# A change to a kernel

A Trainium2 kernel in raw Bass. Each change is traced through the code before it is run; then its result is given, and at the end why.

## The inputs

From the reference program:

~~~python
kernel_name = 'mk_recurrent_d1_jaxref_r8_9edaf7'
_drawn_inputs = setup_inputs
def setup_inputs(seed: int=0):
    np.random.seed(seed)
    _w = jnp.asarray
    def _L0_attn_setup():
        import jax, jax.numpy as jnp
        import numpy as np
        import math
        B, S, D = (1, 256, 512)
        H, KV, HD = (32, 8, 128)
        GROUPS = H // KV
        SYS_LEN, IMG_LEN = (35, 72)
        ENH, SUP = (1.5, 0.5)
        ROPE_BASE = 10000.0
        def _rope_cos_sin(seq_len, dtype):
            inv_freq = 1.0 / ROPE_BASE ** (jnp.arange(0, HD, 2, dtype=jnp.float32) / HD)
            pos = jnp.arange(seq_len, dtype=jnp.float32)
            freqs = pos[:, None] * inv_freq[None, :]
            emb = jnp.concatenate([freqs, freqs], axis=-1)
            return (jnp.cos(emb).astype(dtype), jnp.sin(emb).astype(dtype))
        def _rotate_half(x):
            x1, x2 = (x[..., :HD // 2], x[..., HD // 2:])
            return jnp.concatenate([-x2, x1], axis=-1)
        key = jax.random.key(seed)
        ks = jax.random.split(key, 5)
        scale = 0.02
        return {'hidden_states': jax.random.normal(ks[0], (B, S, D), dtype=jnp.float32), 'wq': jax.random.normal(ks[1], (H * HD, D), dtype=jnp.float32) * scale, 'wk': jax.random.normal(ks[2], (KV * HD, D), dtype=jnp.float32) * scale, 'wv': jax.random.normal(ks[3], (KV * HD, D), dtype=jnp.float32) * scale, 'wo': jax.random.normal(ks[4], (D, H * HD), dtype=jnp.float32) * scale}
    _L0_attn_in = _L0_attn_setup()
    def _L0_ffn_setup():
        import jax, jax.numpy as jnp
        import numpy as np
        LORA_SCALE = 16.0 / jnp.sqrt(16.0)
        TOP_K = 2
        key = jax.random.key(seed)
        k1, k2, k3, k4 = jax.random.split(key, 4)
        B_, S, D, O, E, R = (4, 256, 512, 512, 4, 16)
        x = jax.random.normal(k1, (B_, S, D), dtype=jnp.float32)
        router_w = jax.random.normal(k2, (E, D), dtype=jnp.float32) * 0.02
        A = jax.random.normal(k3, (E, R, D), dtype=jnp.float32) * 0.02
        B = jax.random.normal(k4, (O,), dtype=jnp.float32)
        B = jax.random.normal(k4, (E, O, R), dtype=jnp.float32) * 0.02
        return {'x': x, 'router_w': router_w, 'A': A, 'B': B}
    _L0_ffn_in = _L0_ffn_setup()
    _d = {'L0_attn_hidden_states': _L0_attn_in['hidden_states'], 'L0_attn_wq': _L0_attn_in['wq'], 'L0_attn_wk': _L0_attn_in['wk'], 'L0_attn_wv': _L0_attn_in['wv'], 'L0_attn_wo': _L0_attn_in['wo'], 'L0_ffn_router_w': _L0_ffn_in['router_w'], 'L0_ffn_A': _L0_ffn_in['A'], 'L0_ffn_B': _L0_ffn_in['B']}
    _x0 = _d['L0_attn_hidden_states']
    _d['L0_attn_hidden_states'] = jax.random.normal(jax.random.fold_in(jax.random.key(seed), 1), (8, 256, 512), dtype=_x0.dtype)
    del _x0
    return _d
def setup_inputs(seed=0):
    import zlib
    import numpy as np
    out = dict(_drawn_inputs(seed))
    spreads = {}
    factors = {'L0_attn_wq': 8.0,
     'L0_attn_wk': 8.0,
     'L0_attn_wv': 8.0,
     'L0_attn_wo': 8.0,
     'L0_ffn_router_w': 8.0,
     'L0_ffn_A': 8.0,
     'L0_ffn_B': 8.0}
    for name, (base, spread) in spreads.items():
        noise = np.random.default_rng([zlib.crc32(name.encode()), seed]).standard_normal(out[name].shape)
        drawn = base * np.exp(spread * noise) if base else spread * noise
        out[name] = jnp.asarray(drawn.astype(out[name].dtype))
    for name, factor in factors.items():
        out[name] = (out[name] * factor).astype(out[name].dtype)
    return out
~~~

## The kernel

This version passes the check below. Parts that the changes do not touch are left out, as marked.

~~~python
from contextlib import ExitStack
import numpy as np
import concourse.bass as bass
from concourse import mybir
F32 = mybir.dt.float32
F32R = mybir.dt.float32r
ALU = mybir.AluOpType
ACT = mybir.ActivationFunctionType
AX = mybir.AxisListType
P = 128
BATCHES, SEQ, DM = 8, 256, 512
HEADS, KV_HEADS, HD = 32, 8, 128
GROUP = HEADS // KV_HEADS
EXPERTS, RANK = 4, 16
# ... lines 15 to 18 left out
TOKENS = BATCHES * SEQ
TILES = TOKENS // P
BLOCK = 2 * SEQ
BLOCKS = TOKENS // BLOCK
BLOCK_TILES = BLOCK // P
UNITS = KV_HEADS * BLOCKS
# ... lines 25 to 28 left out
WK, WQ, WV, WO = 0, 1, 5, 6
CHUNKS = 10
AR = EXPERTS * RANK + EXPERTS
ER = EXPERTS * RANK
T_COSQ, T_SINQ, T_COSK, T_SINK, T_MASK, T_RATIO, T_IDENT = 0, 256, 512, 768, 1024, 1280, 1408
# ... lines 34 to 40 stand in the diff
LAST = UNITS - 1
def loop(eng, first, end, body):
    with eng.Fori(first, end) as i:
        body(i)
def build(nc, x, w_seq, a_r, b_t, tables, out):
# ... lines 46 to 49 left out
    with ctx:
# ... lines 51 to 86 left out
        v_hi = sb("v_hi", [P, BLOCK_TILES, HD], F32R)
        v_lo = sb("v_lo", [P, BLOCK_TILES, HD], F32R)
# ... lines 89 to 92 left out
        v_T = sb("v_T", [P, BLOCK])
# ... lines 94 to 107 left out
        ident = tab[:, T_IDENT:T_IDENT + P]
        bank_a = pb("bank_a", [P, 512])
        bank_b = pb("bank_b", [P, 512])
        pair = [pb("pair0", [P, 2, 512]), pb("pair1", [P, 2, 512])]
        pv_ps = pb("pv_ps", [P, 512])
        o_ps = pb("o_ps", [P, 512])
# ... lines 114 to 132 left out
        xlo_done = sem("xlo_done")
# ... lines 134 to 147 left out
        proj_done = [sem(f"proj_done_{k}") for k in KINDS + ["v"]]
# ... lines 149 to 151 left out
        cos_done = [sem(f"cos_done_{k}") for k in KINDS]
        sum_done = [sem(f"sum_done_{k}") for k in KINDS]
        qhi_done = [sem(f"qhi_done_{k}") for k in KINDS]
        q_ready = [sem(f"q_ready_{k}") for k in KINDS]
        vT_done = sem("vT_done")
        vhi_done = sem("vhi_done")
        v_ready = sem("v_ready")
# ... lines 159 to 165 left out
        probs_ready = sem("probs_ready")
        pT_ps = sem("pT_ps")
        pThi_done = sem("pThi_done")
        pT_ready = sem("pT_ready")
        pv_done = sem("pv_done")
        attnhi_done = sem("attnhi_done")
        attn_ready = sem("attn_ready")
        o_done = sem("o_done")
        y_added = sem("y_added")
# ... lines 175 to 178 left out
        X_FIRST = 2 * BLOCK_TILES
        SIDE_X = TILES - X_FIRST
        THROUGH = ("x", "ar", "mt", "gt", "d")
        steps = [("x", t) for t in range(X_FIRST, TILES)]
        for b in range(BLOCKS):
            steps += [("ar", b), ("mt", b)]
# ... lines 185 to 201 stand in the diff
            if uses > SIDE_X:
                eng.wait_ge(side_out, uses - SIDE_X)
            elif uses:
                eng.wait_ge(xlo_done, X_FIRST + uses)
        silu_at = {i: before + 1 - SIDE_X for what, i, before in side_plan.values() if what == "d"}
        last_d = max(at for at, (what, _, _) in side_plan.items() if what == "d")
# ... lines 208 to 210 left out
        def is_unit(u, n):
            return isinstance(u, int) and u == n
        def value(eng, v):
            return v if isinstance(v, int) else eng.snap(v)
# ... lines 215 to 221 stand in the diff
                sp.dma_start(x_sb[:, t, :], x_t[t, :, :]).then_inc(x0_in[t], 16)
            for c in range(len(landing)):
                sp.dma_start(landing[c], w_seq[c, :, :]).then_inc(land_in[c], 16)
            for b in range(1, BLOCKS):
# ... lines 226 to 231 left out
            def load_chunk(g, c):
                before = (c - 2) % CHUNKS
# ... lines 234 to 269 left out
        def _(pool):
# ... lines 271 to 274 left out
            def inverse_std(b, t=None):
                s = slice(BLOCK_TILES * b, BLOCK_TILES * (b + 1)) if t is None else slice(t, t + 1)
                n = BLOCK_TILES if t is None else 1
                pool.wait_ge(vareps_done, BLOCK_TILES + b if t is None else t + 1)
                nc.gpsimd.tensor_tensor(rstd[:, s], meanvar[:, s, 1], minus_half[:, 0:n], ALU.pow).then_inc(rstd_done, 1)
# ... lines 280 to 287 left out
            def first_low(c):
                pool.wait_ge(whi_done, c + 1)
                nc.gpsimd.tensor_tensor(w_lo[:, c, :], landing[c], w_hi[:, c, :].bitcast(F32), ALU.subtract)\
                    .then_inc(w_ready[c], 1)
# ... lines 292 to 297 left out
            def add_residual(t, s):
                y = y_sum[:, t, :]
                pool.wait_ge(y_gated, t + 1)
                nc.gpsimd.tensor_tensor(y, y, xg[s][0], ALU.add).then_inc(y_final, 1)
            for t in range(BLOCK_TILES):
                inverse_std(0, t)
            for c in range(WQ + 2):
                first_low(c)
            inverse_std(1)
# ... lines 307 to 377 stand in the diff
                    mm = nc.tensor.matmul(dst, w(a, c), xs[:, c, bass.ds(x0, BLOCK)], start=(c == 0 and n == 0),
                                          stop=(c == DC - 1 and n == 2))
            return mm
        def turn_x(t, bank):
            nc.tensor.wait_ge(norm_done, t + 1)
            for c in range(DC):
                mm = nc.tensor.transpose(bank[:, c * P:(c + 1) * P], x_sb[:, t, c * P:(c + 1) * P], ident)
            mm.then_inc(xpose_done, 1)
        def pe_side(u, j, p):
            side = side_at(u, j, p)
            if side is None:
                return
            pe = nc.tensor
# ... lines 391 to 397 stand in the diff
            t0 = BLOCK_TILES * i
            if what == "x":
                if before == 0:
                    pe.wait_ge(xlo_done, X_FIRST)
# ... lines 402 to 407 left out
            elif what == "mt":
                for t in range(BLOCK_TILES):
                    mm = nc.tensor.transpose(o_ps[:, AR * t:AR * (t + 1)], mid_T[:, t * P:(t + 1) * P],
                                             ident[0:AR, 0:AR])
                mm.then_inc(side_ps, 1)
            elif what == "gt":
# ... lines 414 to 416 left out
                for t in range(BLOCK_TILES):
                    mm = nc.tensor.transpose(o_ps[0:ER, t * P:(t + 1) * P], mid[:, t0 + t, 0:ER], ident)
                mm.then_inc(side_ps, 1)
# ... lines 420 to 423 left out
        def project(kind, bank, chunk, x0, weights):
            nc.tensor.wait_ge(w_ready[chunk], weights)
            three_pass(bank[:, :], lambda w, c: (w_hi, w_lo)[w][:, chunk, c * P:(c + 1) * P], x0)\
# ... lines 427 to 433 stand in the diff
            k0, k1 = slice(SEQ * b, SEQ * b + P), slice(SEQ * b, SEQ * b + SEQ)
            late = slice(SEQ * b + P, SEQ * b + SEQ)
            for h in range(2):
# ... lines 437 to 440 left out
                for n, (a, k) in enumerate(((q_hi, k_hi), (q_hi, k_lo), (q_lo, k_hi))):
                    mm = nc.tensor.matmul(ps[:, h, 2 * P:], a[:, head, late], k[:, k1], start=(n == 0), stop=(n == 2))
            mm.then_inc(scores_done, 1)
        def turn_probs(j):
            ps = pair[j % 2]
            for h in range(2):
                for s in range(ROWS // P):
                    mm = nc.tensor.transpose(ps[:, h, s * P:(s + 1) * P], probs[:, j % 2, h, s * P:(s + 1) * P], ident)
            mm.then_inc(pT_ps, 1)
        def prob_value(j):
# ... lines 451 to 454 left out
            for i, (dst, v, kb, p, c) in enumerate(parts):
                mm = nc.tensor.matmul(dst, v[:, 2 * b + kb, :], p[:, :, c:c + (P if kb else SEQ)], start=(i == 0), stop=(i == 5))
            mm.then_inc(pv_done, 1)
        def output_heads(b, t, bank, heads, weights=None):
            rows = slice(SEQ * b + P * t, SEQ * b + P * (t + 1))
            for h in heads:
                if weights is not None:
                    nc.tensor.wait_ge(w_ready[WO + h], weights)
                for i, (a, w) in enumerate(((attn_hi, w_hi), (attn_hi, w_lo), (attn_lo, w_hi))):
# ... lines 464 to 532 stand in the diff
            def keep_clock(columns, times):
                for _ in range(times):
                    nc.tensor.matmul(o_ps[:, 0:columns], ident, tab[:, 0:columns], start=True, stop=True)
# ... lines 536 to 539 left out
            keep_clock(512, 1)
            pe.wait_ge(xlo_done, BLOCK_TILES)
            project(K, bank_a, WK, 0, 1)
# ... lines 543 to 568 stand in the diff
            pe_unit(LAST)
            n = 4 * UNITS
            for t in range(2):
                output_heads(1, t, (bank_a, bank_b)[t], range(0, 2))
            pe.wait_ge(attn_ready, n)
            for t in range(2):
                output_heads(1, t, (bank_a, bank_b)[t], range(2, GROUP)).then_inc(o_done, 1)
        def x_high(t, bank):
            nc.scalar.wait_ge(xpose_done, t + 1)
            nc.scalar.activation(xT_hi[:, :, t * P:(t + 1) * P], bank.rearrange("p (c t) -> p c t", c=DC),
                                 ACT.Copy).then_inc(xhi_done, 1)
        def store_silu(t):
            nc.scalar.wait_ge(side_out, silu_at[t])
            nc.scalar.dma_start(g_dram[t, :, :], silu[:, t % 2, :]).then_inc(gate_out[t % 2], 16)
        def act_side(u, j, p):
# ... lines 584 to 617 left out
        def q_high(kind, count, used):
            act = nc.scalar
            act.wait_ge(sum_done[kind], count)
            if used is not None:
                act.wait_ge(scores_done, used)
            nc.scalar.activation(q_hi[:, kind - H0, :], cosx[:, BUF[kind], :], ACT.Copy).then_inc(qhi_done[kind], 1)
        def k_high(count, used):
            act = nc.scalar
            act.wait_ge(sum_done[K], count)
            if used is not None:
                act.wait_ge(scores_done, used)
            nc.scalar.activation(k_hi, k_full[:, :], ACT.Copy).then_inc(qhi_done[K], 1)
        def copy_vT(count, before_count):
            act = nc.scalar
# ... lines 632 to 644 stand in the diff
            nc.scalar.activation(probs[:, j % 2, :, 0:P], pair[j % 2][:, :, P:2 * P], ACT.Copy).then_inc(hilo_done, 1)
        def exponents(j, done):
            act = nc.scalar
            act.wait_ge(masked_done, done)
# ... lines 649 to 655 left out
        def normalise_rows(j, done):
# ... lines 657 to 664 left out
        def rows_high(j, done, before):
            act = nc.scalar
            act.wait_ge(pT_ps, done)
            if before is not None:
                act.wait_ge(pv_done, before)
            nc.scalar.activation(pT_hi[:, :, :], pair[j % 2][:, :, 0:ROWS], ACT.Copy).then_inc(pThi_done, 1)
        def attn_high(j, done, old):
            act = nc.scalar
            act.wait_ge(pv_done, done)
            if old is not None:
                act.wait_ge(o_done, old)
# ... lines 676 to 723 stand in the diff
            nc.scalar.dma_start(bT, b_t).then_inc(bT_in, 16)
            def first_high(c):
                nc.scalar.wait_ge(land_in[c], 16)
                nc.scalar.activation(w_hi[:, c, :], landing[c], ACT.Copy).then_inc(whi_done, 1)
            for t in range(BLOCK_TILES - 1):
                x_high(t, first_banks[t])
            first_high(WK)
            x_high(BLOCK_TILES - 1, first_banks[BLOCK_TILES - 1])
# ... lines 732 to 760 stand in the diff
            act_unit(LAST)
        def statistics(tiles, count):
            dve = nc.vector
            for t in tiles:
                ins = nc.vector.bn_stats(stats[:, t % BLOCK_TILES, :], x_sb[:, t, :])
            ins.then_inc(stat_done, 1)
            dve.wait_ge(stat_done, count)
# ... lines 768 to 778 left out
        def block_statistics(b):
            nc.vector.wait_ge(x_in[b], 16)
            statistics(range(BLOCK_TILES * b, BLOCK_TILES * (b + 1)), BLOCK_TILES + b)
        def block_normalise(b):
            normalise(range(BLOCK_TILES * b, BLOCK_TILES * (b + 1)), BLOCK_TILES + b)
# ... lines 784 to 857 left out
        def cos_product(kind, bank, count, old=None, old_count=None):
# ... lines 859 to 866 left out
        def rotate(kind, count):
# ... lines 868 to 872 left out
        def q_low(kind, count):
            nc.vector.wait_ge(qhi_done[kind], count)
            h = kind - H0
            nc.vector.tensor_tensor(q_lo[:, h, :], cosx[:, BUF[kind], :], q_hi[:, h, :].bitcast(F32), ALU.subtract)\
                .then_inc(q_ready[kind], 1)
        def k_low(count):
            nc.vector.wait_ge(qhi_done[K], count)
# ... lines 880 to 886 stand in the diff
            s = (slice(None), slice(2 * (j % 2), 2 * (j % 2) + 2), slice(SEQ * (j // 2), SEQ * (j // 2 + 1)))
            nc.vector.tensor_tensor(attn_lo[s], pv_ps[:, :].rearrange("p (h q) -> p h q", h=2),
                                    attn_hi[s].bitcast(F32), ALU.subtract).then_inc(attn_ready, 1)
        def rows_low(j, done):
            nc.vector.wait_ge(pThi_done, done)
            nc.vector.tensor_tensor(pT_lo[:, :, :], pair[j % 2][:, :, 0:ROWS], pT_hi[:, :, :].bitcast(F32),
                                    ALU.subtract).then_inc(pT_ready, 1)
        def mask_rows(j, done):
# ... lines 895 to 914 left out
        def row_inverse(done):
            nc.vector.wait_ge(exp_done, done)
            nc.vector.reciprocal(row_inv[:, :], row_sum[:, :]).then_inc(inv_done, 1)
        def add_tile(tile, done, start=False, final=None, bank=o_ps, xg_set=None, tail=False):
# ... lines 919 to 924 left out
            nc.vector.tensor_tensor(y, bank[:, :], y, ALU.add).then_inc(y_added, 1)
            if final is None:
                return
            dve.wait_ge(y_added, done)
            dve.wait_ge(xg_in[xg_set], value(dve, 32 * (final // 2 + 1)) if xg_set < 2 else 32)
            nc.vector.tensor_tensor(y, y, xg[xg_set][1], ALU.mult).then_inc(y_gated, 1)
            if tail:
# ... lines 932 to 995 stand in the diff
                dve.wait_ge(x0_in[t], 16)
                statistics([t], t + 1)
                if t > 0:
# ... lines 999 to 1004 left out
            cos_product(K, bank_a, 1)
            block_normalise(1)
            cos_product(H0, bank_b, 1)
# ... lines 1008 to 1036 stand in the diff
                add_tile(t, n - 1 + i, final=t, bank=(bank_a, bank_b)[i], xg_set=2 * i, tail=True)
def kernel(**inputs):
    import concourse.bacc as bacc
# ... lines 1040 to 1047 left out
    ar = np.concatenate([np.asarray(inputs["L0_ffn_A"]).reshape(EXPERTS * RANK, DM),
# ... lines 1049 to 1070 left out
~~~

## The check

Each version is built for the chip and then run in the instruction-level simulator with its race detector on. The run must end, and the outputs must be finite and agree with the reference within bounds. A version can fail by a data race, a semaphore race, a deadlock, NaN or inf, wrong values, a read of memory that it has not written, or a refusal by the build. The simulator fills memory that was never written with NaN and refuses most reads of bytes that still belong to an earlier tile. The race detector takes semaphore waits and drains, with what follows from them, as order. Queue order serves between TensorE's matmuls and transposes, except in the row-tile case below; on another engine it does not order a compute instruction's write after an earlier compute instruction's read, whatever the distance. It also counts as data races, when nothing orders them, two engines on one PSUM bank and 32-partition quadrant, reads included; two matmuls from different row tiles of one tiling mode into one bank and quadrant; and two Pool instructions in which different Q7 cores both read or both write the same 16 partitions, the cores being counted from each operand's start partition. A wait on an engine's compute instruction covers its earlier compute instructions. Most reads of SBUF or PSUM bytes last written under another tensor's name are refused, padding included.

## Change 1, to the kernel above

~~~diff
--- before.py
+++ after.py
@@ -34,7 +34,7 @@
 T_COLS = 1536
 K, H0, H1, H2, H3 = range(5)
 KINDS = ["k", "h0", "h1", "h2", "h3"]
-BUF = {K: 0, H0: 1, H1: 0, H2: 1, H3: 0}
+BUF = {K: 0, H0: 1, H1: 1, H2: 0, H3: 1}
 V = 5
 WRITTEN = 7
 FINAL = UNITS - BLOCKS
@@ -185,17 +185,17 @@
         steps += [("route", 0), ("exp", 0), ("route", 1)]
         for b in range(BLOCKS):
             steps += [("gt", b)] + [("d", BLOCK_TILES * b + t) for t in range(BLOCK_TILES)]
-        places = [(0, 1, 3), (0, 2, 0), (0, 2, 3), (0, 3, 0), (0, 3, 3), (1, 0, 0), (1, 0, 3), (1, 1, 0)]
-        places += [(1, 2, 3), (1, 3, 0), (1, 3, 3), (2, 0, 0), (2, 0, 3), (2, 1, 0), (2, 1, 3), (2, 2, 0)]
-        places += [(2, 2, 1), (2, 2, 2), (2, 2, 3)]
-        later = [(u, j, p) for u in range(2, WRITTEN) for j in range(4) for p in (0, 3)]
-        places += [at for at in later if at >= (2, 3, 0)][:20]
+        free = [(u, j, p) for u in range(WRITTEN) for j in (1, 2) for p in range(4)]
+        places = [at for at in free if at <= (0, 2, 1)] + [(1, 1, 0), (1, 1, 1)]
+        places += [at for at in free if at >= (1, 2, 1) and at[2] != 3][:len(steps) - len(places)]
         assert len(places) == len(steps)
         side_plan, through_ps = {}, 0
         for place, (what, i) in zip(places, steps):
             side_plan[place] = (what, i, through_ps)
             through_ps += what in THROUGH
-        assert all(at < (3, 2, 0) for at, (what, _, _) in side_plan.items() if what in ("x", "ar", "mt", "route", "exp"))
+        assert all(at < (3, 3, 0) for at, (what, _, _) in side_plan.items() if what in ("x", "ar", "mt", "route", "exp"))
+        assert all(at < (0, 2, 2) for at, (what, i, _) in side_plan.items() if what == "x" and i < X_FIRST + BLOCK_TILES)
+        assert all(at < (1, 2, 2) for at, (what, _, _) in side_plan.items() if what == "x")
         def side_uses(u, j, p):
             return sum(1 for at, (what, _, _) in side_plan.items() if at < (u, j, p) and what in THROUGH)
         def wait_side(eng, uses):
@@ -215,7 +215,7 @@
         def slots(eng, u):
             return {c: value(eng, 4 * u + c) for c in range(-2, 8)}
         def units(eng, u):
-            return [value(eng, u + c) if c else u for c in range(3)]
+            return [value(eng, u + c) if c else u for c in range(4)]
         @block.sync
         def _(sp):
             for t in range(BLOCK_TILES):
@@ -307,71 +307,70 @@
             first_low(WQ + 2)
             pool.wait_ge(tables_in, 16)
             sin_product(K, 1)
+            first_low(WV)
+            sin_product(H0, 1)
             first_low(WQ + 3)
-            sin_product(H0, 1)
-            first_low(WV)
             sin_product(H1, 1)
             sin_product(H2, 1)
             sin_product(H3, 1)
+            sin_product(H0, 2)
+            inverse_std(2)
+            sin_product(K, 2)
             def group(g, g_next):
                 first = is_unit(g, 0)
                 u0 = value(pool, 4 * g)
+                old = None if g_next is None else value(pool, u0 + 4)
                 for i in range(BLOCKS):
-                    last = g_next is None and i == BLOCKS - 1
-                    ahead = None if last else value(pool, u0 + i + 2)
-                    used = None if last else value(pool, u0 + i + 2)
-                    for j in range(4):
-                        if g_next is None and 4 * i + j > 2:
-                            add_residual(4 * i + j - 3, (4 * i + j - 3) % 2)
-                        if j == 0 and not last:
-                            sin_product(K, ahead)
-                        if j == 0 and i == 0 and first:
-                            inverse_std(2)
-                        if j == 1:
-                            if i == 0 and not first:
-                                pool.wait_ge(o_done, value(pool, 4 * u0))
-                                split(g, WO)
-                            if not last:
-                                sin_product(H0, ahead)
-                            if i == 0 and not first:
-                                split(g, WO + 1)
-                            if not last:
-                                sin_product(H1, ahead)
-                            if i == 0 and first:
-                                inverse_std(3)
-                                split(g, WO)
-                                split(g, WO + 1)
-                        if j == 2:
-                            if i == 0:
-                                split(g, WO + 2)
-                            if not last:
-                                sin_product(H2, ahead)
-                            if i == 0:
-                                split(g, WO + 3)
-                            if not last:
-                                sin_product(H3, ahead)
-                        if g_next is None:
-                            continue
-                        if (i, j) == (2, 1):
-                            pool.wait_ge(proj_done[K], used)
-                            split(g_next, WK)
-                            pool.wait_ge(proj_done[H0], used)
-                            split(g_next, WQ)
-                        elif (i, j) == (2, 2):
-                            pool.wait_ge(proj_done[H1], used)
-                            split(g_next, WQ + 1)
-                        elif (i, j) == (2, 3):
-                            pool.wait_ge(proj_done[H2], used)
-                            split(g_next, WQ + 2)
-                            pool.wait_ge(proj_done[H3], used)
-                            split(g_next, WQ + 3)
-                        elif (i, j) == (3, 0):
-                            pool.wait_ge(proj_done[V], value(pool, u0 + i + 1))
-                            split(g_next, WV)
+                    c2 = None if g_next is None and i == 3 else value(pool, u0 + i + 2)
+                    c3 = None if g_next is None and i >= 2 else value(pool, u0 + i + 3)
+                    if g_next is not None and i == 2:
+                        split(g_next, WQ)
+                    if g_next is None and i > 0:
+                        add_residual(4 * i - 2, 0)
+                        add_residual(4 * i - 1, 1)
+                    if i == 0:
+                        if not first:
+                            pool.wait_ge(o_done, value(pool, 4 * u0))
+                        if first:
+                            inverse_std(3)
+                        split(g, WO)
+                        split(g, WO + 1)
+                    if c2 is not None:
+                        sin_product(H1, c2)
+                    if i == 0:
+                        split(g, WO + 2)
+                    if c2 is not None:
+                        sin_product(H2, c2)
+                    if i == 0:
+                        split(g, WO + 3)
+                    if c2 is not None:
+                        sin_product(H3, c2)
+                    if g_next is not None and i == 2:
+                        pool.wait_ge(proj_done[H1], old)
+                        split(g_next, WQ + 1)
+                    if c3 is not None:
+                        sin_product(K, c3)
+                    if c3 is not None:
+                        sin_product(H0, c3)
+                    if g_next is not None and i == 1:
+                        pool.wait_ge(proj_done[K], old)
+                        split(g_next, WK)
+                        pool.wait_ge(proj_done[H0], old)
+                    if g_next is not None and i == 2:
+                        pool.wait_ge(proj_done[H2], old)
+                        split(g_next, WQ + 2)
+                        pool.wait_ge(proj_done[H3], old)
+                        split(g_next, WQ + 3)
+                        pool.wait_ge(proj_done[V], old)
+                        split(g_next, WV)
+                    if g_next is None:
+                        add_residual(4 * i, 0)
+                        if i < 3:
+                            add_residual(4 * i + 1, 1)
             group(0, 1)
             loop(pool, 1, KV_HEADS - 1, lambda g: group(g, pool.snap(g + 1)))
             group(KV_HEADS - 1, None)
-            add_residual(TILES - 3, (TILES - 3) % 2)
+            add_residual(TILES - 3, 1)
         def three_pass(dst, w, x0):
             for c in range(DC):
                 for n, (a, xs) in enumerate(((0, xT_hi), (0, xT_lo), (1, xT_hi))):
@@ -391,7 +390,7 @@
             what, i, before = side
             if what not in THROUGH:
                 return
-            tiles = max(0, 4 * u + j - 2 + (p == 3))
+            tiles = 4 * u
             if tiles:
                 pe.wait_ge(y_added, tiles)
             wait_side(pe, before)
@@ -427,7 +426,7 @@
                 .then_inc(proj_done[kind], 1)
         def turn_v():
             for t in range(BLOCK_TILES):
-                mm = nc.tensor.transpose(bank_b[:, t * P:(t + 1) * P], v_T[:, t * P:(t + 1) * P], ident)
+                mm = nc.tensor.transpose(bank_a[:, t * P:(t + 1) * P], v_T[:, t * P:(t + 1) * P], ident)
             mm.then_inc(vt_ps, 1)
         def scores(j):
             b, hp, ps = j // 2, j % 2, pair[j % 2]
@@ -464,69 +463,98 @@
                     mm = nc.tensor.matmul(bank[:, :], a[:, h, rows], w[:, WO + h, :], start=(h == 0 and i == 0),
                                           stop=(h == GROUP - 1 and i == 2))
             return mm
+        def bank_free(kind, count):
+            nc.tensor.wait_ge(cos_done[kind], count)
+        def next_scores(j, done, kinds, count):
+            nc.tensor.wait_ge(pT_ready, done)
+            for kind in kinds:
+                nc.tensor.wait_ge(q_ready[kind], count)
+            scores(j)
+        def output_tile(b, t, attn, before, weights=None, uses=0):
+            pe = nc.tensor
+            if uses:
+                wait_side(pe, uses)
+            pe.wait_ge(attn_ready, attn)
+            if before is not None:
+                pe.wait_ge(y_added, before)
+            output_heads(b, t, o_ps, range(GROUP), weights=weights).then_inc(o_done, 1)
         def pe_unit(u):
             pe = nc.tensor
-            last = is_unit(u, LAST)
-            c0, c1, c2 = units(pe, u)
+            first, last, ahead = is_unit(u, 0), is_unit(u, LAST), not (is_unit(u, LAST) or is_unit(u, LAST - 1))
+            c0, c1, c2, c3 = units(pe, u)
             n4 = slots(pe, u)
-            x_next = value(pe, ((u + 1) % BLOCKS) * BLOCK)
-            w_own = value(pe, u // BLOCKS + 1)
-            w_next = value(pe, (u + 1) // BLOCKS + 1)
-            for j in range(4):
-                n = n4[j]
-                pe.wait_ge(probs_ready, n4[j + 1])
-                turn_probs(j)
-                pe_side(u, j, 0)
-                if not last:
-                    if j == 0:
-                        if isinstance(u, int) and u < BLOCKS - 1:
-                            pe.wait_ge(xlo_done, BLOCK_TILES * (u + 2))
-                        pe.wait_ge(cos_done[H3], c1)
-                        project(K, bank_a, WK, x_next, w_next)
-                    elif j == 1:
-                        pe.wait_ge(cos_done[K], c2)
-                        project(H1, bank_a, WQ + 1, x_next, w_next)
-                    elif j == 2:
-                        pe.wait_ge(cos_done[H1], c2)
-                        project(H3, bank_a, WQ + 3, x_next, w_next)
-                    else:
-                        pe.wait_ge(cos_done[H2], c2)
-                        project(V, bank_b, WV, x_next, w_next)
-                pe_side(u, j, 1)
-                pe.wait_ge(pT_ready, n4[j + 1])
-                if j < 2 or not last:
-                    if j == 2:
-                        for kind in (K, H0, H1):
-                            pe.wait_ge(q_ready[kind], c2)
-                    elif j == 3:
-                        for kind in (H2, H3):
-                            pe.wait_ge(q_ready[kind], c2)
-                    scores((j + 2) % 4)
-                if j == 0:
-                    pe.wait_ge(v_ready, c1)
-                if not (is_unit(u, 0) and j == 0):
-                    pe.wait_ge(attn_ready, n)
-                prob_value(j)
-                pe_side(u, j, 2)
-                if not (is_unit(u, 0) and j < 2):
-                    if isinstance(u, int) and u < WRITTEN:
-                        wait_side(pe, side_uses(u, j, 3))
-                    b, t = ((j - 2) % 4) // 2, j % 2
-                    pe.wait_ge(attn_ready, n4[j - t])
-                    if not (is_unit(u, 0) and j == 2):
-                        pe.wait_ge(y_added, n4[j - 2])
-                    output_heads(b, t, o_ps, range(GROUP), weights=w_own if j == 2 else None).then_inc(o_done, 1)
-                if not last:
-                    if j == 0:
-                        pe.wait_ge(v_ready, c1)
-                        project(H0, bank_b, WQ, x_next, w_next)
-                    elif j == 1:
-                        pe.wait_ge(cos_done[H0], c2)
-                        project(H2, bank_b, WQ + 2, x_next, w_next)
-                    elif j == 3:
-                        pe.wait_ge(vT_done, c2)
-                        turn_v()
-                pe_side(u, j, 3)
+            x_1 = value(pe, ((u + 1) % BLOCKS) * BLOCK)
+            x_2 = value(pe, ((u + 2) % BLOCKS) * BLOCK)
+            w_0 = value(pe, u // BLOCKS + 1)
+            w_1 = value(pe, (u + 1) // BLOCKS + 1)
+            w_2 = value(pe, (u + 2) // BLOCKS + 1)
+            uses = (lambda j: side_uses(u, j, 0)) if isinstance(u, int) and u < WRITTEN else (lambda j: 0)
+            pe.wait_ge(probs_ready, n4[1])
+            turn_probs(0)
+            if not first:
+                output_tile(1, 0, n4[0], n4[-2], uses=uses(0))
+            next_scores(2, n4[1], (), None)
+            pe.wait_ge(v_ready, c1)
+            if not first:
+                pe.wait_ge(attn_ready, n4[0])
+            prob_value(0)
+            if not first:
+                output_tile(1, 1, n4[0], n4[-1])
+            pe.wait_ge(probs_ready, n4[2])
+            turn_probs(1)
+            if not last:
+                bank_free(K, c2)
+                project(H1, bank_a, WQ + 1, x_1, w_1)
+            pe_side(u, 1, 0)
+            next_scores(3, n4[2], (), None)
+            pe.wait_ge(attn_ready, n4[1])
+            prob_value(1)
+            pe_side(u, 1, 1)
+            if not last:
+                bank_free(H0, c2)
+                project(H2, bank_b, WQ + 2, x_1, w_1)
+            pe_side(u, 1, 2)
+            if not last:
+                bank_free(H1, c2)
+                project(V, bank_a, WV, x_1, w_1)
+            pe_side(u, 1, 3)
+            pe.wait_ge(probs_ready, n4[3])
+            turn_probs(2)
+            if not last:
+                bank_free(H2, c2)
+                project(H3, bank_b, WQ + 3, x_1, w_1)
+            pe_side(u, 2, 0)
+            if not last:
+                next_scores(0, n4[3], (K, H0, H1), c2)
+            pe.wait_ge(pT_ready, n4[3])
+            pe.wait_ge(attn_ready, n4[2])
+            prob_value(2)
+            pe_side(u, 2, 1)
+            if ahead:
+                if isinstance(u, int) and u < BLOCKS - 2:
+                    pe.wait_ge(xlo_done, BLOCK_TILES * (u + 3))
+                pe.wait_ge(vT_done, c2)
+                project(K, bank_a, WK, x_2, w_2)
+            pe_side(u, 2, 2)
+            if ahead:
+                bank_free(H3, c2)
+                project(H0, bank_b, WQ, x_2, w_2)
+            pe_side(u, 2, 3)
+            pe.wait_ge(probs_ready, n4[4])
+            turn_probs(3)
+            output_tile(0, 0, n4[2], None if first else n4[0], weights=w_0, uses=uses(3))
+            if not last:
+                next_scores(1, n4[4], (H2, H3), c2)
+            pe.wait_ge(pT_ready, n4[4])
+            pe.wait_ge(attn_ready, n4[3])
+            prob_value(3)
+            if not last:
+                if ahead:
+                    bank_free(K, c3)
+                else:
+                    pe.wait_ge(vT_done, c2)
+                turn_v()
+            output_tile(0, 1, n4[2], n4[1])
         @block.tensor
         def _(pe):
             pe.wait_ge(tables_in, 16)
@@ -543,26 +571,29 @@
             project(H0, bank_b, WQ, 0, 1)
             project(H1, pv_ps, WQ + 1, 0, 1)
             project(H2, o_ps, WQ + 2, 0, 1)
-            pe.wait_ge(cos_done[K], 1)
-            project(H3, bank_a, WQ + 3, 0, 1)
+            bank_free(K, 1)
+            project(V, bank_a, WV, 0, 1)
             turn_x(4, first_banks[4])
             turn_x(5, first_banks[5])
-            pe.wait_ge(cos_done[H0], 1)
-            project(V, bank_b, WV, 0, 1)
+            bank_free(H0, 1)
+            project(H3, bank_b, WQ + 3, 0, 1)
             for kind in (K, H0, H1):
                 pe.wait_ge(q_ready[kind], 1)
             scores(0)
-            pe.wait_ge(cos_done[H1], 1)
+            bank_free(H1, 1)
             turn_x(6, first_banks[6])
-            pe.wait_ge(cos_done[H2], 1)
+            bank_free(H2, 1)
             turn_x(7, first_banks[7])
             pe.wait_ge(vT_done, 1)
             turn_v()
+            pe.wait_ge(xlo_done, X_FIRST)
+            bank_free(H3, 1)
+            project(H0, bank_b, WQ, BLOCK, 1)
             for kind in (H2, H3):
                 pe.wait_ge(q_ready[kind], 1)
-            pe.wait_ge(xlo_done, 6)
             scores(1)
-            pe.wait_ge(xlo_done, X_FIRST)
+            pe.wait_ge(v_ready, 1)
+            project(K, bank_a, WK, BLOCK, 1)
             for u in range(WRITTEN):
                 pe_unit(u)
             loop(pe, WRITTEN, LAST, pe_unit)
@@ -632,13 +663,13 @@
             act.wait_ge(proj_done[V], count)
             if before_count is not None:
                 act.wait_ge(vt_ps, before_count)
-            nc.scalar.activation(v_T[:, :], bank_b[:, :], ACT.Copy).then_inc(vT_done, 1)
+            nc.scalar.activation(v_T[:, :], bank_a[:, :], ACT.Copy).then_inc(vT_done, 1)
         def v_high(count, used):
             act = nc.scalar
             act.wait_ge(vt_ps, count)
             if used is not None:
                 act.wait_ge(pv_done, used)
-            nc.scalar.activation(v_hi[:, :, :], bank_b[:, :].rearrange("p (k d) -> p k d", k=BLOCK_TILES),
+            nc.scalar.activation(v_hi[:, :, :], bank_a[:, :].rearrange("p (k d) -> p k d", k=BLOCK_TILES),
                                  ACT.Copy).then_inc(vhi_done, 1)
         def low_scores(j, done):
             nc.scalar.wait_ge(scores_done, done)
@@ -676,48 +707,65 @@
             nc.scalar.activation(attn_hi[:, 2 * (j % 2):2 * (j % 2) + 2, SEQ * (j // 2):SEQ * (j // 2 + 1)],
                                  pv_ps[:, :].rearrange("p (h q) -> p h q", h=2), ACT.Copy).then_inc(attnhi_done, 1)
         def act_unit(u):
-            first, last = is_unit(u, 0), is_unit(u, LAST)
-            c0, c1, c2 = units(nc.scalar, u)
+            first, last, ahead = is_unit(u, 0), is_unit(u, LAST), not (is_unit(u, LAST) or is_unit(u, LAST - 1))
+            c0, c1, c2, c3 = units(nc.scalar, u)
             n4 = slots(nc.scalar, u)
-            for j in range(4):
-                n = n4[j]
-                end = last and j == 3
-                if j == 0:
-                    v_high(c1, None if first else n4[0])
-                rows_high(j, n4[j + 1], None if first and j == 0 else n)
-                act_side(u, j, 0)
-                if j == 1 and not last:
-                    swap_halves(H0, bank_b, c2, H2, c1)
-                elif j == 2 and not last:
-                    swap_halves(H2, bank_b, c2, H0, c2)
-                    q_high(H1, c2, n4[3])
-                elif j == 3 and not last:
-                    q_high(H3, c2, n4[4])
-                if not end:
-                    exponents((j + 1) % 4, n4[j + 2])
-                if j == 0 and not last:
-                    swap_halves(K, bank_a, c2, H3, c1)
-                elif j == 1 and not last:
-                    swap_halves(H1, bank_a, c2, K, c2)
-                elif j == 2 and not last:
-                    swap_halves(H3, bank_a, c2, H1, c2)
-                elif j == 3 and not last:
-                    copy_vT(c2, c1)
-                act_side(u, j, 1)
-                if j < 2 or not last:
-                    low_scores((j + 2) % 4, n4[j + 3])
-                if j == 1 and not last:
-                    k_high(c2, n4[4])
-                    q_high(H0, c2, n4[3])
-                elif j == 2 and not last:
-                    q_high(H2, c2, n4[4])
-                if not end:
-                    normalise_rows((j + 1) % 4, n4[j + 2])
-                attn_high(j, n4[j + 1], None if first and j < 3 else n4[(-2, -2, 0, 0)[j]])
-                act_side(u, j, 2)
-                act_side(u, j, 3)
-                if is_unit(u, last_d[0]) and j == last_d[1]:
-                    store_silu(TILES - 1)
+            rows_high(0, n4[1], None if first else n4[0])
+            normalise_rows(1, n4[2])
+            low_scores(2, n4[3])
+            if not last:
+                q_high(H0, c2, n4[3])
+            attn_high(0, n4[1], None if first else n4[-2])
+            exponents(2, n4[3])
+            rows_high(1, n4[2], n4[1])
+            normalise_rows(2, n4[3])
+            if not last:
+                swap_halves(H1, bank_a, c2, H0, c2)
+            act_side(u, 1, 0)
+            low_scores(3, n4[4])
+            if not last:
+                k_high(c2, n4[4])
+            attn_high(1, n4[2], None if first else n4[-2])
+            act_side(u, 1, 1)
+            if not last:
+                q_high(H1, c2, n4[3])
+            exponents(3, n4[4])
+            if not last:
+                swap_halves(H2, bank_b, c2, K, c2)
+            act_side(u, 1, 2)
+            normalise_rows(3, n4[4])
+            if not last:
+                copy_vT(c2, c1)
+            act_side(u, 1, 3)
+            rows_high(2, n4[3], n4[2])
+            if not last:
+                q_high(H2, c2, n4[4])
+                swap_halves(H3, bank_b, c2, H1, c2)
+            act_side(u, 2, 0)
+            if not last:
+                low_scores(0, n4[5])
+            attn_high(2, n4[3], None if first else n4[0])
+            act_side(u, 2, 1)
+            if not last:
+                exponents(0, n4[5])
+                q_high(H3, c2, n4[4])
+            if ahead:
+                swap_halves(K, bank_a, c3, H2, c2)
+            act_side(u, 2, 2)
+            if not last:
+                normalise_rows(0, n4[5])
+            if ahead:
+                swap_halves(H0, bank_b, c3, H3, c2)
+            act_side(u, 2, 3)
+            rows_high(3, n4[4], n4[3])
+            if not last:
+                low_scores(1, n4[6])
+            attn_high(3, n4[4], None if first else n4[0])
+            if not last:
+                v_high(c2, n4[4])
+                exponents(1, n4[6])
+            if is_unit(u, last_d[0]):
+                store_silu(TILES - 1)
         @block.scalar
         def _(act):
             nc.scalar.dma_start(tab[:, :], tables).then_inc(tables_in, 16)
@@ -732,29 +780,33 @@
             for c in range(WQ, WQ + 3):
                 first_high(c)
             swap_halves(K, bank_a, 1, None, None)
+            first_high(WV)
+            swap_halves(H0, bank_b, 1, None, None)
             first_high(WQ + 3)
-            swap_halves(H0, bank_b, 1, None, None)
-            first_high(WV)
             k_high(1, None)
-            swap_halves(H1, pv_ps, 1, K, 1)
+            swap_halves(H1, pv_ps, 1, H0, 1)
             q_high(H0, 1, None)
-            swap_halves(H2, o_ps, 1, H0, 1)
+            swap_halves(H2, o_ps, 1, K, 1)
             q_high(H1, 1, None)
-            swap_halves(H3, bank_a, 1, H1, 1)
+            copy_vT(1, None)
             x_high(4, first_banks[4])
             x_high(5, first_banks[5])
+            swap_halves(H3, bank_b, 1, H1, 1)
             act.wait_ge(w_ready[WQ + 2], 1)
             act.wait_ge(w_ready[WQ + 3], 1)
             act.wait_ge(w_ready[WV], 1)
             low_scores(0, 1)
             q_high(H2, 1, None)
-            copy_vT(1, None)
             x_high(6, first_banks[6])
             x_high(7, first_banks[7])
+            v_high(1, None)
             q_high(H3, 1, None)
             exponents(0, 1)
+            swap_halves(H0, bank_b, 2, H3, 1)
             low_scores(1, 2)
             normalise_rows(0, 1)
+            swap_halves(K, bank_a, 2, H2, 1)
+            exponents(1, 2)
             for u in range(WRITTEN):
                 act_unit(u)
             loop(act, WRITTEN, LAST, act_unit)
@@ -880,7 +932,7 @@
             nc.vector.tensor_tensor(k_lo, k_full[:, :], k_hi.bitcast(F32), ALU.subtract).then_inc(q_ready[K], 1)
         def v_low(count):
             nc.vector.wait_ge(vhi_done, count)
-            nc.vector.tensor_tensor(v_lo[:, :, :], bank_b[:, :].rearrange("p (k d) -> p k d", k=BLOCK_TILES),
+            nc.vector.tensor_tensor(v_lo[:, :, :], bank_a[:, :].rearrange("p (k d) -> p k d", k=BLOCK_TILES),
                                     v_hi[:, :, :].bitcast(F32), ALU.subtract).then_inc(v_ready, 1)
         def attn_low(j, done):
             nc.vector.wait_ge(attnhi_done, done)
@@ -932,64 +984,84 @@
                 dve.wait_ge(y_gated, final + 1)
                 dve.wait_ge(y_final, final)
                 nc.vector.tensor_tensor(y, y, xg[xg_set][0], ALU.add).then_inc(y_final, 1)
-        def dve_unit(u, final_from=4):
-            first, last = is_unit(u, 0), is_unit(u, LAST)
-            c0, c1, c2 = units(nc.vector, u)
+        def dve_unit(u):
+            first, last, ahead = is_unit(u, 0), is_unit(u, LAST), not (is_unit(u, LAST) or is_unit(u, LAST - 1))
+            c0, c1, c2, c3 = units(nc.vector, u)
             n4 = slots(nc.vector, u)
-            for j in range(4):
-                n = n4[j]
-                end = last and j == 3
-                if j == 0:
-                    v_low(c1)
-                rows_low(j, n4[j + 1])
-                dve_side(u, j, 0)
-                if j == 1 and not last:
-                    cos_product(H0, bank_b, c2, H2, c1)
-                elif j == 2 and not last:
-                    cos_product(H2, bank_b, c2, H0, c2)
-                    q_low(H1, c2)
-                elif j == 3 and not last:
-                    q_low(H3, c2)
-                if not end:
-                    row_inverse(n4[j + 2])
-                if j == 0 and not last:
-                    cos_product(K, bank_a, c2, H3, c1)
-                elif j == 1 and not last:
-                    rotate(H0, c2)
-                    cos_product(H1, bank_a, c2)
-                elif j == 2 and not last:
-                    rotate(H2, c2)
-                    cos_product(H3, bank_a, c2, H1, c2)
-                if first and j == 0:
-                    block_statistics(2)
-                elif first and j == 1:
-                    block_normalise(2)
-                    block_statistics(3)
-                elif first and j == 2:
-                    block_normalise(3)
-                if is_unit(u, 1) and j == 2:
-                    split_ar()
-                dve_side(u, j, 1)
-                if j < 2 or not last:
-                    mask_rows((j + 2) % 4, n4[j + 3])
-                if j == 0 and not last:
-                    rotate(K, c2)
-                elif j == 1 and not last:
-                    k_low(c2)
-                    q_low(H0, c2)
-                    rotate(H1, c2)
-                elif j == 2 and not last:
-                    q_low(H2, c2)
-                    rotate(H3, c2)
-                attn_low(j, n4[j + 1])
-                dve_side(u, j, 2)
-                if not (first and j < 2):
-                    final = None
-                    if j >= final_from:
-                        final = value(nc.vector, n4[j - 2] - 4 * FINAL)
-                    add_tile(value(nc.vector, (4 * u + j + TILES - 2) % TILES), n4[j - 1],
-                             start=isinstance(u, int) and 4 * u + j - 2 < TILES, final=final, xg_set=j % 2)
-                dve_side(u, j, 3)
+            closing = isinstance(u, int) and u >= FINAL
+            def tile_in(b, t):
+                k = 2 * b + t
+                back = 4 if b else 0
+                final = 4 * (u - FINAL) + k - back if closing and not (u == FINAL and b) else None
+                add_tile(value(nc.vector, (4 * u + k - back + TILES) % TILES), value(nc.vector, 4 * u + k + 1 - back),
+                         start=isinstance(u, int) and u - b < BLOCKS, final=final, xg_set=t)
+            rows_low(0, n4[1])
+            if not first:
+                tile_in(1, 0)
+            mask_rows(2, n4[3])
+            if not last:
+                q_low(H0, c2)
+            attn_low(0, n4[1])
+            if not first:
+                tile_in(1, 1)
+            if first:
+                block_normalise(2)
+                block_statistics(3)
+            row_inverse(n4[3])
+            rows_low(1, n4[2])
+            if not last:
+                cos_product(H1, bank_a, c2, H0, c2)
+            dve_side(u, 1, 0)
+            mask_rows(3, n4[4])
+            if not last:
+                rotate(H1, c2)
+                k_low(c2)
+            attn_low(1, n4[2])
+            dve_side(u, 1, 1)
+            if first:
+                block_normalise(3)
+            if not last:
+                q_low(H1, c2)
+                cos_product(H2, bank_b, c2)
+            dve_side(u, 1, 2)
+            row_inverse(n4[4])
+            if not last:
+                rotate(H2, c2)
+            dve_side(u, 1, 3)
+            if is_unit(u, 1):
+                split_ar()
+            rows_low(2, n4[3])
+            if not last:
+                q_low(H2, c2)
+                cos_product(H3, bank_b, c2, H1, c2)
+            dve_side(u, 2, 0)
+            if not last:
+                mask_rows(0, n4[5])
+                rotate(H3, c2)
+            attn_low(2, n4[3])
+            dve_side(u, 2, 1)
+            if not last:
+                row_inverse(n4[5])
+                q_low(H3, c2)
+            if ahead:
+                cos_product(K, bank_a, c3, H2, c2)
+            dve_side(u, 2, 2)
+            if ahead:
+                rotate(K, c3)
+                cos_product(H0, bank_b, c3, H3, c2)
+            dve_side(u, 2, 3)
+            rows_low(3, n4[4])
+            tile_in(0, 0)
+            if ahead:
+                rotate(H0, c3)
+            if not last:
+                mask_rows(1, n4[6])
+            attn_low(3, n4[4])
+            if not last:
+                v_low(c2)
+            tile_in(0, 1)
+            if not last:
+                row_inverse(n4[6])
         @block.vector
         def _(dve):
             for t in range(BLOCK_TILES):
@@ -1008,29 +1080,35 @@
             rotate(K, 1)
             k_low(1)
             rotate(H0, 1)
-            cos_product(H1, pv_ps, 1)
             q_low(H0, 1)
+            cos_product(H1, pv_ps, 1, H0, 1)
+            cos_product(H2, o_ps, 1)
             rotate(H1, 1)
-            cos_product(H2, o_ps, 1, H0, 1)
             q_low(H1, 1)
             rotate(H2, 1)
-            cos_product(H3, bank_a, 1, H1, 1)
             x_low(4, first_banks[4])
             x_low(5, first_banks[5])
+            cos_product(H3, bank_b, 1, H1, 1)
             mask_rows(0, 1)
             q_low(H2, 1)
-            rotate(H3, 1)
             x_low(6, first_banks[6])
             x_low(7, first_banks[7])
+            rotate(H3, 1)
+            v_low(1)
             q_low(H3, 1)
             row_inverse(1)
+            cos_product(H0, bank_b, 2, H3, 1)
             mask_rows(1, 2)
+            rotate(H0, 2)
+            block_statistics(2)
+            cos_product(K, bank_a, 2, H2, 1)
+            rotate(K, 2)
+            row_inverse(2)
             for u in range(WRITTEN):
                 dve_unit(u)
             loop(dve, WRITTEN, FINAL, dve_unit)
-            dve_unit(FINAL, final_from=2)
-            loop(dve, FINAL + 1, LAST, lambda u: dve_unit(u, final_from=0))
-            dve_unit(LAST, final_from=0)
+            for u in range(FINAL, UNITS):
+                dve_unit(u)
             n = 4 * UNITS
             for i in range(2):
                 t = TILES - 2 + i
~~~

### Trace

1. The diff, hunk by hunk.
   - `BUF`: H1 moves to 1, H2 to 0, H3 to 1.
   - Side work: new `places` from `free`, plus two new asserts.
   - `units` now returns four values, up to u+3.
   - Pool: prologue reordered (WV before WQ+3, `sin_product(H0, 2)`, `sin_product(K, 2)`), `group` rewritten.
   - `pe_side`: `tiles = 4 * u`; `turn_v` moves to `bank_a`.
   - PE: `bank_free`, `next_scores`, `output_tile`, a straight-line `pe_unit` with `ahead`, and a prologue that projects K and H0 of block 1.
   - ACT: `copy_vT` and `v_high` read `bank_a`; new `act_unit` with `ahead`; new prologue.
   - DVE: `v_low` reads `bank_a`; new `dve_unit` with `ahead`; new prologue; units 28 to 31 unrolled in Python.

2. `BUF`. The order of use is K(0), H0(1), H1(1), H2(0), H3(1), then the next K(0), H0(1). The `old` arguments are H1 after H0, H3 after H1, K after H2, H0 after H3. `cos_product(H2, bank_b, c2)` has none; its predecessor in buffer 0 is K. `k_low(c2)` stands before it on DVE and waits `qhi_done[K]`, which follows `sum_done[K]`. The body of `cos_product` is left out, but the pairs agree with the table.

3. `places`. Steps: 8 "x" + 8 "ar"/"mt" + 3 + 4 "gt" + 16 "d" = 39. Places: (0,1,0..3), (0,2,0), (0,2,1), (1,1,0), (1,1,1) make 8. The last slice has 2 from unit 1 and 30 from units 2 to 6, 32 available for 31 needed. The first 19 steps end at (3,1,2), below (3,3,0). Tiles 8 to 11 lie at (0,1,p); the last "x" is at (1,1,1). All asserts hold.

4. `tiles = 4 * u`. Before slot (u,1,0), DVE has added 2 tiles in unit 0, 4 in each further complete unit, and 2 more at the start of unit u: 2 + 4(u-1) + 2 = 4u for u ≥ 1. The count is met, and no output of unit u follows it before the side slots.

5. Prologue weights. Can `first_low(WV)` run on the wrong increment, now that ACT makes WV before WQ+3? It waits `whi_done` ≥ 6, which needs all six `first_high` calls, WQ+3 included. ACT reaches the sixth after `swap_halves(H0, bank_b, 1, None, None)`, which has no earlier buffer user to await. Closed by the count 6.

6. Prologue order. `turn_v` writes `bank_a` after `vT_done` ≥ 1; `project(K, bank_a, WK, BLOCK, 1)` comes after `v_ready` ≥ 1, and `v_low` itself waits `vhi_done`. `project(H0, bank_b, WQ, BLOCK, 1)` waits `cos_done[H3]` ≥ 1 and `xlo_done` ≥ 8. On DVE `x_low(6)` and `x_low(7)` precede `cos_product(H0, bank_b, 2, H3, 1)`, so no cycle shows. Pool's `inverse_std(2)` awaits statistics that DVE issues before `cos_product(K, bank_a, 2, H2, 1)`. No stop there.

7. `bank_a` in a unit. The next unit's `project(H1, bank_a, ...)` names only `bank_free(K, c2)`, while `bank_a` then holds turned V. Does anything await the V readers? `pe.wait_ge(v_ready, c1)` stands earlier in the same unit, and u+1 is the count of that very turn. The Trainium skill's page on PSUM makes a shared bank × quadrant a collision, so an order is needed, and this wait gives it.

8. Query reuse. `q_high(H0, c2, n4[3])`: scores 0 and 2 read heads 0 and 1, and scores(2) of unit u is count 4u+3. H2, H3 and K use 4u+4. `v_high(c2, n4[4])` covers the four `prob_value` calls of unit u.

9. `ahead` at the end. `ahead = not (is_unit(u, LAST) or is_unit(u, LAST - 1))`, and `is_unit` is `isinstance(u, int) and u == n`. UNITS = 8 × 4 = 32, LAST = 31, LAST - 1 = 30. On PE: `for u in range(WRITTEN)` gives integers 0 to 6, `loop(pe, WRITTEN, LAST, pe_unit)` gives 7 to 30 as a loop variable, then `pe_unit(LAST)`. Is unit 30 recognised? Inside `Fori` the variable is not an int, as `value` with its `snap` shows, so `is_unit(u, 30)` is False and `ahead` is True for every loop trip. The trip u = 30 therefore emits the work for unit 32.

10. PE at u = 30. After `pe.wait_ge(vT_done, c2)` with c2 = 32 comes `project(K, bank_a, WK, x_2, w_2)`, where w_2 = 32 // 4 + 1 = 9. `project` executes `nc.tensor.wait_ge(w_ready[chunk], weights)`, so `w_ready[WK]` must reach 9. `first_low(WK)` gives 1 and `split(g_next, WK)` runs for g_next = 1 to 7; `group(KV_HEADS - 1, None)` splits no WK. The body of `split` is left out, but a wait of g+1 for group g fits one increment per call: 8 in all.

11. The same trip without that left-out body. Further on, `bank_free(K, c3)` waits `cos_done[K]` ≥ 33. The printed DVE code makes K products with counts 1 and 2 in the prologue and c3 = 3 to 32 in units 0 to 29. DVE runs `for u in range(FINAL, UNITS)` with FINAL = 28 as integers, so its unit 30 has `ahead` False and makes no product 33. Pool agrees with DVE: in the last group `c3` is None for i ≥ 2. ACT, looped by `loop(act, WRITTEN, LAST, act_unit)`, agrees with PE and would call `swap_halves(K, bank_a, 33, H2, 32)`.

12. An earlier trip for contrast, u = 10: w_2 = 4, `split` of group 3 supplies it; c3 = 13, DVE's own loop supplies it. Only the trip 30 has no producer. The old code guarded solely with `last`, which is an integer call outside the loop, so the unchanged loop bounds sufficed there.

13. Weighing. As far as the printed code shows, the banks, buffers, side slots and prologue close. The look-ahead in trip 30 is certain on every schedule: PE waits for a ninth weight set, and beyond it for a 33rd K product, neither of which any engine produces. Unit 31's scores and the outputs after it never run, so the run should stop with PE, and then ACT and the rest, waiting for ever.

Verdict before the run: it deadlocks (chance of passing: 3 in 100).

### Result

The version deadlocked.

~~~text
DeadlockException: Deadlock detected!
simulate(): machine quiescent with 13 timeline(s) still parked — deadlock:
  The program has branches, so an instruction said to be still to come may never run.
  Core 0: PE is stuck at I-6226 (FusedRegOps, just before kernel.py:377): w_ready0 (Sem141) is 8 and must be >= 9. Everything found on this core that adds to it has run; PL I-459 (TensorTensor, kernel.py:286) is the last in program order.
  Core 0: DVE is stuck at I-6077 (TensorTensor, kernel.py:944): pThi_done (Sem200) is 123 and must be >= 124. ACT I-4318 (Activation, kernel.py:701) adds 1 on each pass of its loop, and ACT is stuck in that loop at I-4417; 7 more instructions would add to i
~~~

## Trying a fix

Steps 9 and 10 hold: `w_ready0` (`w_ready[WK]`) stays at 8 while PE needs 9, in trip 30. DVE's `pThi_done` 123 against 124 is downstream; its message is cut. PE and ACT both need integer unit 30, so `ahead` becomes False; DVE has it.

~~~diff
--- before.py
+++ after.py
@@ -597,5 +597,6 @@
             for u in range(WRITTEN):
                 pe_unit(u)
-            loop(pe, WRITTEN, LAST, pe_unit)
+            loop(pe, WRITTEN, LAST - 1, pe_unit)
+            pe_unit(LAST - 1)
             pe_unit(LAST)
             n = 4 * UNITS
@@ -810,5 +811,6 @@
             for u in range(WRITTEN):
                 act_unit(u)
-            loop(act, WRITTEN, LAST, act_unit)
+            loop(act, WRITTEN, LAST - 1, act_unit)
+            act_unit(LAST - 1)
             act_unit(LAST)
         def statistics(tiles, count):
~~~

PE and ACT now loop over 7 to 29 and take 30 as an integer, so no K or H0 of block 32 is asked for. Before `turn_v`, PE waits `vT_done` 32. Output counts close at 126 plus 2 in the tail, and Pool's residuals at 14. The risk is a fault in unit 31 or the tail, which the deadlock hid, or in left-out side helpers given integer 30; both look small. Chance of passing: 85 in 100.

The patched version passed the check.

The pass confirms that PE and ACT may make unit 30 as an integer call; the patched version was not run on a chip. The patch cures the fault: the surplus work is no longer issued, no wait is loosened and the look-ahead stays for units 0 to 29. The forecast's "no K or H0 of block 32" should say unit 32, since `BLOCKS` is 4. No run tested the PE or ACT hunk alone.

## Why change 1 failed

A guard that tests for a Python integer holds only where the unit is handed over as one: `is_unit` requires `isinstance(u, int)`, so inside this kernel's runtime loops it is False whatever the trip. The old `last` was safe because `LAST` was always called outside the loops.

The surplus wait is in the program itself, so by the code a chip would hang too (not run).

The trace in hindsight. The verdict before the run was right. Steps 9 and 10 decided it. The message confirms the total of 8, which step 10 took partly from the left-out body of `split` ("fits one increment per call").

Step 13 is false in part in "Unit 31's scores and the outputs after it never run": in trip 30 `next_scores(0, n4[3], (K, H0, H1), c2)` stands before the K projection at which PE stopped, so score group 0 of unit 31 did run, and only groups 1 to 3 did not.

The deadlock settles only unit 30; step 2's reading of the left-out `cos_product` body is borne out, as far as the check reaches, by the pass of the patched version.

To carry over. When a change adds a guard for one trip that tests for a Python integer, check that every engine whose code relies on the guard makes that trip outside its runtime loop, and compare the highest count the loop waits for with the increments that exist.
